# Final group-norm scaling and residual add redistributed over the scalar, GPSIMD and vector engines

A Trainium2 kernel in raw Bass, reviewed for correctness before it was run.

## The reference

~~~python
import numpy as np
import jax
import jax.numpy as jnp
def _softmax(x, axis=-1):
    return jax.nn.softmax(x, axis=axis)
def _gelu(x):
    return jax.nn.gelu(x, approximate=True)
def _silu(x):
    return jax.nn.silu(x)
def _sigmoid(x):
    return jax.nn.sigmoid(x)
def _layernorm(x, axis=-1, eps=1e-05):
    m = jnp.mean(x, axis=axis, keepdims=True)
    v = jnp.var(x, axis=axis, keepdims=True)
    return (x - m) / jnp.sqrt(v + eps)
def _scatter_add(tgt, idx, src, axis=0):
    return tgt.at[idx].add(src)
def _segment_sum(src, seg, n):
    return jax.ops.segment_sum(src, seg, n)
kernel_name = 'mk_conv_preact_d1_conv_nchw256_r4_664ca6'
def setup_inputs(seed: int=0):
    np.random.seed(seed)
    _w = jnp.asarray
    def _rec_inputs():
        import jax
        import jax.numpy as jnp
        _gk = jax.random.key(seed)
        x = -0.0003929 + 0.9999 * jax.random.normal(jax.random.fold_in(_gk, 1), (16, 64, 16, 16), jnp.float32)
        return x
    x = _rec_inputs()
    def _L0_conv_setup():
        import jax, jax.numpy as jnp
        import numpy as np
        HEADS = 8
        DIM_HEAD = 16
        DIM = 64
        HIDDEN = HEADS * DIM_HEAD
        EPS = 1e-05
        def group_norm(x, w, b, groups, eps=EPS):
            B, C, H, W = x.shape
            xg = x.reshape(B, groups, C // groups, H, W)
            mu = xg.mean(axis=(2, 3, 4), keepdims=True)
            var = xg.var(axis=(2, 3, 4), keepdims=True)
            xg = (xg - mu) * jax.lax.rsqrt(var + eps)
            x = xg.reshape(B, C, H, W)
            return x * w[None, :, None, None] + b[None, :, None, None]
        key = jax.random.key(seed)
        ks = jax.random.split(key, 4)
        B, H, W = (16, 16, 16)
        x = jax.random.normal(ks[0], (B, DIM, H, W), dtype=jnp.float32)
        qkv_w = jax.random.normal(ks[1], (3 * HIDDEN, DIM), dtype=jnp.float32) * 0.02
        qkv_b = jnp.zeros((3 * HIDDEN,), dtype=jnp.float32)
        out_w = jax.random.normal(ks[2], (DIM, HIDDEN), dtype=jnp.float32) * 0.02
        out_b = jnp.zeros((DIM,), dtype=jnp.float32)
        gn1_w = jnp.ones((DIM,), dtype=jnp.float32)
        gn1_b = jnp.zeros((DIM,), dtype=jnp.float32)
        gn2_w = jnp.ones((DIM,), dtype=jnp.float32)
        gn2_b = jnp.zeros((DIM,), dtype=jnp.float32)
        return {'x': x, 'gn1_w': gn1_w, 'gn1_b': gn1_b, 'qkv_w': qkv_w, 'qkv_b': qkv_b, 'out_w': out_w, 'out_b': out_b, 'gn2_w': gn2_w, 'gn2_b': gn2_b}
    _L0_conv_all = _L0_conv_setup()
    _L0_conv_in = {k: v for k, v in _L0_conv_all.items() if k in ('gn1_w', 'gn1_b', 'qkv_w', 'qkv_b', 'out_w', 'out_b', 'gn2_w', 'gn2_b')}
    del _L0_conv_all
    return {'x': x, 'L0_conv_gn1_w': _L0_conv_in['gn1_w'], 'L0_conv_gn1_b': _L0_conv_in['gn1_b'], 'L0_conv_qkv_w': _L0_conv_in['qkv_w'], 'L0_conv_qkv_b': _L0_conv_in['qkv_b'], 'L0_conv_out_w': _L0_conv_in['out_w'], 'L0_conv_out_b': _L0_conv_in['out_b'], 'L0_conv_gn2_w': _L0_conv_in['gn2_w'], 'L0_conv_gn2_b': _L0_conv_in['gn2_b']}
def reference(x, L0_conv_gn1_w, L0_conv_gn1_b, L0_conv_qkv_w, L0_conv_qkv_b, L0_conv_out_w, L0_conv_out_b, L0_conv_gn2_w, L0_conv_gn2_b):
    import jax
    import jax.numpy as jnp
    def _L0_conv_ref(x, gn1_w, gn1_b, qkv_w, qkv_b, out_w, out_b, gn2_w, gn2_b):
        import jax, jax.numpy as jnp
        import numpy as np
        HEADS = 8
        DIM_HEAD = 16
        DIM = 64
        HIDDEN = HEADS * DIM_HEAD
        EPS = 1e-05
        def group_norm(x, w, b, groups, eps=EPS):
            B, C, H, W = x.shape
            xg = x.reshape(B, groups, C // groups, H, W)
            mu = xg.mean(axis=(2, 3, 4), keepdims=True)
            var = xg.var(axis=(2, 3, 4), keepdims=True)
            xg = (xg - mu) * jax.lax.rsqrt(var + eps)
            x = xg.reshape(B, C, H, W)
            return x * w[None, :, None, None] + b[None, :, None, None]
        B, C, H, W = x.shape
        n = H * W
        scale = DIM_HEAD ** (-0.5)
        res = x
        xn = group_norm(x, gn1_w, gn1_b, 32)
        qkv = jnp.einsum('oc,bchw->bohw', qkv_w, xn) + qkv_b[None, :, None, None]
        q, k, v = jnp.split(qkv, 3, axis=1)
        q = q.reshape(B, HEADS, DIM_HEAD, n) * scale
        k = k.reshape(B, HEADS, DIM_HEAD, n)
        v = v.reshape(B, HEADS, DIM_HEAD, n)
        q_norm = jax.nn.softmax(q, axis=-1)
        k_norm = jax.nn.softmax(k, axis=-2)
        context = jnp.einsum('bhdn,bhen->bhde', k_norm, v)
        out = jnp.einsum('bhde,bhdn->bhen', context, q_norm)
        out = out.reshape(B, HIDDEN, H, W)
        out = jnp.einsum('oc,bchw->bohw', out_w, out) + out_b[None, :, None, None]
        out = group_norm(out, gn2_w, gn2_b, 1)
        return out + res
    def _gn(v, G=32, eps=1e-05):
        B_, C_, H_, W_ = v.shape
        g = v.reshape(B_, G, C_ // G, H_, W_)
        m = jnp.mean(g, axis=(2, 3, 4), keepdims=True)
        s = jnp.var(g, axis=(2, 3, 4), keepdims=True)
        return ((g - m) / jnp.sqrt(s + eps)).reshape(v.shape)
    def _ln_c(v, eps=1e-06):
        m = jnp.mean(v, axis=1, keepdims=True)
        s = jnp.var(v, axis=1, keepdims=True)
        return (v - m) / jnp.sqrt(s + eps)
    def _ln_t(v, eps=1e-05):
        m = jnp.mean(v, axis=-1, keepdims=True)
        s = jnp.var(v, axis=-1, keepdims=True)
        return (v - m) / jnp.sqrt(s + eps)
    def _to_tokens(v):
        B_, C_, H_, W_ = v.shape
        return v.reshape(B_, C_, H_ * W_).transpose(0, 2, 1)
    def _from_tokens(t, like):
        B_, C_, H_, W_ = like.shape
        return t.transpose(0, 2, 1).reshape(B_, C_, H_, W_)
    x = x + _L0_conv_ref(_gn(x), L0_conv_gn1_w, L0_conv_gn1_b, L0_conv_qkv_w, L0_conv_qkv_b, L0_conv_out_w, L0_conv_out_b, L0_conv_gn2_w, L0_conv_gn2_b)
    return x
_drawn_inputs = setup_inputs
def setup_inputs(seed=0):
    import zlib
    import numpy as np
    out = dict(_drawn_inputs(seed))
    spreads = {'L0_conv_gn1_w': (1.0, 0.6),
     'L0_conv_gn1_b': (0.0, 0.507),
     'L0_conv_qkv_b': (0.0, 0.1),
     'L0_conv_out_b': (0.0, 0.1),
     'L0_conv_gn2_w': (1.0, 0.2),
     'L0_conv_gn2_b': (0.0, 0.1)}
    factors = {'L0_conv_qkv_w': 3.233}
    for name, (base, spread) in spreads.items():
        noise = np.random.default_rng([zlib.crc32(name.encode()), seed]).standard_normal(out[name].shape)
        drawn = base * np.exp(spread * noise) if base else spread * noise
        out[name] = jnp.asarray(drawn.astype(out[name].dtype))
    for name, factor in factors.items():
        out[name] = (out[name] * factor).astype(out[name].dtype)
    return out
~~~

## The kernel before

This version passed the check below.

~~~python
import numpy as np
import concourse.bass as bass
import concourse.mybir as mybir
from contextlib import ExitStack
F32 = mybir.dt.float32
F32R = mybir.dt.float32r
ALU = mybir.AluOpType
ACT = mybir.ActivationFunctionType
AX = mybir.AxisListType
IMAGES, CHANNELS, SIDE = 16, 64, 16
PIX = SIDE * SIDE
HEADS, DIM = 8, 16
HIDDEN = HEADS * DIM
PAIRS = IMAGES // 2
P = 2 * CHANNELS
CHUNKS = PIX // 128
BLOCKS = 2 * CHUNKS
GROUPS = 32
GROUP_CH = CHANNELS // GROUPS
EPS = 1e-5
QSCALE = DIM ** -0.5
GROUPED = ((0, 1), (1, 4), (4, 8))
LAST = len(GROUPED) - 1
DMA = 16
GN1_W, GN1_B, OUT_B, GN2_W, GN2_B, LOW_ROW, PARAMS = range(7)
TILE = 64
TILES = HIDDEN // TILE
CENTER, AVG_IMAGE, MATRICES = slice(0, P), slice(P, 2 * P), 2 * P + TILE
HEAD_MASK = slice(2 * P, 2 * P + TILE)
Q, KV = slice(0, HIDDEN), slice(HIDDEN, 3 * HIDDEN)
FOLDS = CHANNELS + 1
IMAGE_SIZE = CHANNELS * PIX
EARLY = 2
WARM = (7, 4, 7, 4)
def attention_kernel(nc, x, params, weights, b_qkv, matrices, out):
    ctx = ExitStack()
    with ctx:
        def sb(name, shape, dt=F32):
            return ctx.enter_context(nc.sbuf_tensor(name, shape, dt))
        def sem(name):
            return ctx.enter_context(nc.semaphore(name))
        def bank(name, shape):
            return ctx.enter_context(nc.psum_tensor(name, shape, F32))
        x_sb = sb("x_sb", [P, PAIRS, PIX])
        par_avg = sb("par_avg", [P, PARAMS + P])
        par, avg_group = par_avg[:, 0:PARAMS], par_avg[:, PARAMS:PARAMS + P]
        mats = sb("mats", [P, MATRICES])
        w_all = sb("w_all", [P, 3 * HIDDEN + FOLDS])
        w_f, wo_sb = w_all[:, 0:3 * HIDDEN], w_all[:, 3 * HIDDEN:]
        brow = sb("brow", [P, 3 * HIDDEN])
        bhigh = sb("bhigh", [P, 3 * HIDDEN], F32R)
        bsplit = sb("bsplit", [P, 3 * HIDDEN], F32R)
        ones = sb("ones", [P, 128], F32R)
        scales = sb("scales", [P, PIX], F32R)
        xstat = sb("xstat", [P, PAIRS, 6])
        xmv = sb("xmv", [P, PAIRS, 2])
        dev = sb("dev", [P, PAIRS])
        dev2 = sb("dev2", [P, PAIRS])
        gvar = sb("gvar", [P, PAIRS])
        minus_mean_x = sb("minus_mean_x", [P, PAIRS])
        scaled_mean = sb("scaled_mean", [P, PAIRS])
        pow_in = sb("pow_in", [P, 2, PAIRS])
        rstd = sb("rstd", [P, 2, PAIRS])
        minus_half = sb("minus_half", [P, PAIRS])
        coef_a = sb("coef_a", [P, PAIRS])
        mean_a = sb("mean_a", [P, PAIRS])
        coef_b = sb("coef_b", [P, PAIRS])
        coef_p = sb("coef_p", [P, PAIRS])
        mean_r = sb("mean_r", [P, PAIRS])
        rest0 = sb("rest0", [P, PAIRS])
        xn = sb("xn", [P, 2, PIX])
        kmx = sb("kmx", [128, BLOCKS * HEADS])
        ek = sb("ek", [128, 2, BLOCKS * HIDDEN])
        tree = sb("tree", [128, BLOCKS * HEADS, 8])
        tree2 = sb("tree2", [128, BLOCKS * HEADS, 4])
        tree3 = sb("tree3", [128, BLOCKS * HEADS, 2])
        ks = sb("ks", [128, 2, BLOCKS * HEADS])
        rks = sb("rks", [128, BLOCKS * HEADS])
        vs = sb("vs", [128, 2, BLOCKS * HIDDEN])
        nqmax = sb("nqmax", [HIDDEN, 2, 2])
        eq = sb("eq", [HIDDEN, 2, 2, PIX])
        qs = sb("qs", [HIDDEN, 2, 2])
        rq = sb("rq", [HIDDEN, 2, 2])
        ctxm = sb("ctxm", [HIDDEN, 2, TILE])
        fold = sb("fold", [HIDDEN, 2, 2, FOLDS])
        obc = sb("obc", [P, 1])
        nb = sb("nb", [P, 2])
        oc = sb("oc", [P, 2, PIX])
        osq = sb("osq", [P, PIX])
        ssq = sb("ssq", [P, 2])
        ve = sb("ve", [P, 2])
        orstd = sb("orstd", [P, 2])
        coef_o = sb("coef_o", [P, 2])
        skip = sb("skip", [P, PAIRS, PIX])
        res = sb("res", [P, PAIRS, PIX])
        kv_ps = [bank(f"kv_ps{u}", [128, 2, CHUNKS, 2, HEADS, DIM]) for u in range(2)]
        q_ps = bank("q_ps", [128, 2, 2, PIX])
        o_ps = [bank(f"o_ps{u}", [128, 512]) for u in range(2)]
        MEAN, VAR = PIX + 2 * TILE, PIX + 2 * TILE + 1
        AVG, OBC = 512 - 2 * PAIRS, 512 - 2 * PAIRS - 1
        gavg_banks = (o_ps[0], o_ps[1], o_ps[1])
        x_in = [sem(f"x_in{n}") for n in range(len(GROUPED))]
        par_in, mats_in, w_in, b_in = (sem(n) for n in ("par_in", "mats_in", "w_in", "b_in"))
        half_ready, b_zero, ones_ready, scales_ready = sem("half_ready"), sem("b_zero"), sem("ones_ready"), sem("scales_ready")
        w_ready, bhigh_ready, b_ready = sem("w_ready"), sem("bhigh_ready"), sem("b_ready")
        wsum_step, wsum_ready = sem("wsum_step"), sem("wsum_ready")
        obc_ready = sem("obc_ready")
        xstat_ready, xmv_ready, gavg_done = sem("xstat_ready"), sem("xmv_ready"), sem("gavg_done")
        dev_ready, dev2_ready, gvar_ready = sem("dev_ready"), sem("dev2_ready"), sem("gvar_ready")
        mean_x_ready, scaled_ready = sem("mean_x_ready"), sem("scaled_ready")
        pow_ready, rstd_ready, mean_a_ready = sem("pow_ready"), sem("rstd_ready"), sem("mean_a_ready")
        pow0_ready, rstd0_ready, mean_r_ready = sem("pow0_ready"), sem("rstd0_ready"), sem("mean_r_ready")
        coef_ready, rest_ready = sem("coef_ready"), sem("rest_ready")
        xn_ready = [sem(f"xn_ready{u}") for u in range(2)]
        kv_done = [sem(f"kv_done{n}") for n in range(2)]
        q_done = [sem(f"q_done{n}") for n in range(2)]
        kmax_ready, ksub_ready, kexp_ready = sem("kmax_ready"), sem("ksub_ready"), sem("kexp_ready")
        tree_step = sem("tree_step")
        ksum_ready, rks_ready, vs_ready = sem("ksum_ready"), sem("rks_ready"), sem("vs_ready")
        qmax_ready, qexp_ready, rq_ready = sem("qmax_ready"), sem("qexp_ready"), sem("rq_ready")
        ctx_done, ctxm_ready, fold_done, fold_ready = (
            sem("ctx_done"), sem("ctxm_ready"), sem("fold_done"), sem("fold_ready"))
        out_done, nb_ready = sem("out_done"), sem("nb_ready")
        ssq_ready, oc_ready, var_done = sem("ssq_ready"), sem("oc_ready"), sem("var_done")
        ve_ready, gn2_ready, coef_o_ready = sem("ve_ready"), sem("gn2_ready"), sem("coef_o_ready")
        skip_ready, res_ready = sem("skip_ready"), sem("res_ready")
        stored = sem("stored")
        def rows(image):
            return slice(image * CHANNELS, (image + 1) * CHANNELS)
        def folded(image):
            return slice(image * FOLDS, (image + 1) * FOLDS)
        def context_of(r):
            return o_ps[r][:, PIX:PIX + 2 * TILE].rearrange("p (i d) -> p i d", i=2)
        def there(p):
            return 0 <= p < PAIRS
        def wait(eng, semaphore, value):
            if value > 0:
                eng.wait_ge(semaphore, value)
        def group_of(p):
            return next(g for g, (a, b) in enumerate(GROUPED) if p < b)
        def of(tensor, p):
            return tensor[:, p:p + 1]
        block = ctx.enter_context(nc.Block())
        @block.sync
        def _(sp):
            x_pair = x.rearrange("(p b) c n -> p (b c) n", b=2)
            o_pair = out.rearrange("(p b) c n -> p (b c) n", b=2)
            for n, (a, b) in enumerate(GROUPED):
                sp.dma_start(x_sb[:, a:b, :], x_pair[a:b].rearrange("p c n -> c p n")).then_inc(x_in[n], DMA)
                if n == 0:
                    sp.dma_start(w_all[:, 0:3 * HIDDEN + CHANNELS], weights).then_inc(w_in, DMA)
            for p in range(PAIRS):
                sp.wait_ge(res_ready, p + 1)
                sp.dma_start(o_pair[p], res[:, p, :]).then_inc(stored, DMA)
            sp.wait_ge(stored, DMA * PAIRS)
        @block.gpsimd
        def _(pool):
            nc.gpsimd.memset(brow[:], 0.0).then_inc(b_zero, 1)
            nc.gpsimd.memset(minus_half[:], -0.5).then_inc(half_ready, 1)
            nc.gpsimd.memset(scales[:].bitcast(F32), QSCALE).then_inc(scales_ready, 1)
            def group_rstd(g):
                a, b = GROUPED[g]
                pool.wait_ge(pow_ready, g + 1)
                nc.gpsimd.tensor_tensor(rstd[:, 1, a:b], pow_in[:, 1, a:b], minus_half[:, a:b],
                                        ALU.pow).then_inc(rstd_ready, 1)
            def residual_rstd():
                pool.wait_ge(pow0_ready, 1)
                nc.gpsimd.tensor_tensor(rstd[:, 0, :], pow_in[:, 0, :], minus_half[:],
                                        ALU.pow).then_inc(rstd0_ready, 1)
            def key_sums(p):
                if not 0 <= p < PAIRS - 1:
                    return
                r = p % 2
                pool.wait_ge(kexp_ready, p + 1)
                wait(pool, tree_step, 3 * p)
                e = ek[:, r, :].rearrange("p (g d) -> p g d", d=DIM)
                nc.gpsimd.tensor_tensor(tree[:], e[:, :, 0:8], e[:, :, 8:16], ALU.add).then_inc(tree_step, 1)
                pool.wait_ge(tree_step, 3 * p + 1)
                nc.gpsimd.tensor_tensor(tree2[:], tree[:, :, 0:4], tree[:, :, 4:8],
                                        ALU.add).then_inc(tree_step, 1)
                pool.wait_ge(tree_step, 3 * p + 2)
                wait(pool, ksum_ready, p)
                nc.gpsimd.tensor_tensor(tree3[:], tree2[:, :, 0:2], tree2[:, :, 2:4],
                                        ALU.add).then_inc(tree_step, 1)
                pool.wait_ge(tree_step, 3 * p + 3)
                wait(pool, rks_ready, p - 1)
                nc.gpsimd.tensor_tensor(ks[:, r, :], tree3[:, :, 0], tree3[:, :, 1],
                                        ALU.add).then_inc(ksum_ready, 1)
            def gn2_scale(p):
                if not there(p):
                    return
                r = p % 2
                pool.wait_ge(ve_ready, p + 1)
                wait(pool, coef_o_ready, p - 1)
                nc.gpsimd.tensor_tensor(orstd[:, r:r + 1], ve[:, r:r + 1], minus_half[:, 0:1],
                                        ALU.pow).then_inc(gn2_ready, 1)
            def residual(p):
                if not there(p):
                    return
                pool.wait_ge(rest_ready, 1)
                nc.gpsimd.tensor_scalar(skip[:, p, :], x_sb[:, p, :], of(coef_p, p), of(rest0, p),
                                        ALU.mult, ALU.add).then_inc(skip_ready, 1)
            pool.wait_ge(half_ready, 1)
            group_rstd(0)
            group_rstd(1)
            key_sums(0)
            key_sums(1)
            key_sums(2)
            group_rstd(2)
            residual_rstd()
            for i in range(3, PAIRS):
                gn2_scale(i - 3)
                key_sums(i)
                residual(i - 3)
            gn2_scale(PAIRS - 3)
            residual(PAIRS - 3)
            residual(PAIRS - 2)
            residual(PAIRS - 1)
            gn2_scale(PAIRS - 2)
            gn2_scale(PAIRS - 1)
        @block.scalar
        def _(act):
            act.dma_start(par_avg[:], params).then_inc(par_in, DMA)
            act.wait_ge(b_zero, 1)
            act.dma_start(brow[0:97:32, :], b_qkv).then_inc(b_in, DMA)
            act.dma_start(mats[:], matrices).then_inc(mats_in, DMA)
            act.preload_act_table(ACT.Exp)
            def bias_high():
                act.wait_ge(b_in, DMA)
                nc.scalar.activation(bhigh[:], brow[:], ACT.Copy).then_inc(bhigh_ready, 1)
            def affine(p):
                if not EARLY <= p < PAIRS:
                    return
                act.wait_ge(coef_ready, group_of(p) + 1)
                for image in range(2):
                    wait(act, kv_done[image], p - 1)
                    wait(act, q_done[image], p - 1)
                nc.scalar.activation(xn[:, p % 2, :], x_sb[:, p, :], ACT.Identity, bias=of(coef_b, p),
                                     scale=of(coef_a, p)).then_inc(xn_ready[p % 2], 1)
            def key_exp(p):
                if not there(p):
                    return
                r = p % 2
                act.wait_ge(ksub_ready, p + 1)
                nc.scalar.activation(ek[:, r, :], ek[:, r, :], ACT.Exp).then_inc(kexp_ready, 1)
            def query_exp(p):
                if not there(p):
                    return
                r = p % 2
                act.wait_ge(qmax_ready, p + 1)
                wait(act, out_done, p - 1)
                wait(act, rq_ready, p - 1)
                for image in range(2):
                    last = nc.scalar.activation(eq[:, r, image, :], q_ps[:, image, 0, :], ACT.Exp,
                                                bias=nqmax[:, r, image:image + 1],
                                                accum_out=qs[:, r, image:image + 1])
                last.then_inc(qexp_ready, 1)
            def fold_copy(p):
                if not there(p):
                    return
                r = p % 2
                act.wait_ge(fold_done, 2 * TILES * (p + 1))
                act.wait_ge(rq_ready, p + 1)
                wait(act, out_done, p - 1)
                for image in range(2):
                    last = nc.scalar.activation(fold[:, r, image, :], o_ps[r][:, folded(image)],
                                                ACT.Copy, scale=rq[:, r, image:image + 1])
                last.then_inc(fold_ready, 1)
            def squares(p):
                if not there(p):
                    return
                r = p % 2
                act.wait_ge(out_done, p + 1)
                act.wait_ge(nb_ready, p + 1)
                wait(act, var_done, p - 1)
                nc.scalar.activation(osq[:], o_ps[r][:, 0:PIX], ACT.Square, bias=of(nb, r),
                                     accum_out=of(ssq, r)).then_inc(ssq_ready, 1)
            def centred(p):
                if not there(p):
                    return
                r = p % 2
                wait(act, res_ready, p - 1)
                nc.scalar.activation(oc[:, r, :], o_ps[r][:, 0:PIX], ACT.Identity,
                                     bias=of(nb, r)).then_inc(oc_ready, 1)
            bias_high()
            key_exp(0)
            query_exp(0)
            for i in range(1, PAIRS):
                affine(i + 1)
                fold_copy(i - 2)
                key_exp(i)
                squares(i - 2)
                centred(i - 2)
                query_exp(i)
            fold_copy(PAIRS - 2)
            squares(PAIRS - 2)
            centred(PAIRS - 2)
            fold_copy(PAIRS - 1)
            squares(PAIRS - 1)
            centred(PAIRS - 1)
        @block.tensor
        def _(pe):
            def warm_up(count, to):
                for n in range(count):
                    nc.tensor.matmul(to, ones[:], ones[:].unsqueeze(1).broadcast_to([P, 4, 128]),
                                     start=True, stop=True, skip_group_check=True)
            def group_average(g):
                a, b = GROUPED[g]
                pe.wait_ge(xmv_ready, g + 1)
                if g == 2:
                    pe.wait_ge(pow_ready, 2)
                    pe.wait_ge(obc_ready, 1)
                ins = nc.tensor.matmul(gavg_banks[g][:, AVG:AVG + 2 * (b - a)], avg_group,
                                       xmv[:, a:b, :], start=True, stop=True, skip_group_check=True)
                if g == 1:
                    pe.wait_ge(mats_in, DMA)
                    ins = nc.tensor.matmul(gavg_banks[g][:, OBC:OBC + 1], mats[:, CENTER],
                                           par[:, OUT_B:OUT_B + 1], start=True, stop=True,
                                           skip_group_check=True)
                ins.then_inc(gavg_done, 1)
            def bias(p):
                r = p % 2
                wait(pe, vs_ready, p - 1)
                pe.wait_ge(b_ready, 1)
                for image in range(2):
                    nc.tensor.matmul(kv_ps[r][:, image, :, :, :, :], ones[rows(image), :],
                                     bsplit[rows(image), KV].unsqueeze(1).broadcast_to(
                                         [CHANNELS, CHUNKS, 2 * HIDDEN]),
                                     start=True, stop=False, skip_group_check=True)
            def keys_values(p):
                if not there(p):
                    return
                r = p % 2
                pe.wait_ge(xn_ready[r], p // 2 + 1)
                for chunk in range(CHUNKS):
                    for image in range(2):
                        ins = nc.tensor.matmul(kv_ps[r][:, image, chunk, :, :, :],
                                               xn[rows(image), r, chunk * 128:(chunk + 1) * 128],
                                               w_f[rows(image), KV], start=False, stop=(chunk == CHUNKS - 1),
                                               skip_group_check=True)
                        if chunk == CHUNKS - 1:
                            ins.then_inc(kv_done[image], 1)
            def queries(p):
                if not there(p):
                    return
                r = p % 2
                wait(pe, qexp_ready, p)
                pe.wait_ge(b_ready, 1)
                pe.wait_ge(w_ready, 1)
                pe.wait_ge(scales_ready, 1)
                for image in range(2):
                    nc.tensor.matmul(q_ps[:, image, 0, :], bsplit[rows(image), Q], scales[rows(image), 0:PIX],
                                     start=True, stop=False, skip_group_check=True)
                for image in range(2):
                    nc.tensor.matmul(q_ps[:, image, 0, :], w_f[rows(image), Q], xn[rows(image), r, :],
                                     start=False, stop=True, skip_group_check=True).then_inc(q_done[image], 1)
            def context(p):
                if not there(p):
                    return
                r = p % 2
                pe.wait_ge(vs_ready, p + 1)
                wait(pe, ve_ready, p - 1)
                if p < 2:
                    pe.wait_ge(pow_ready, 2 * p + 1)
                for image in range(2):
                    for chunk in range(CHUNKS):
                        for t in range(TILES):
                            part = slice(t * TILE, (t + 1) * TILE)
                            blk = (image * CHUNKS + chunk) * HIDDEN
                            cols = slice(blk + t * TILE, blk + (t + 1) * TILE)
                            ins = nc.tensor.matmul(context_of(r)[part, image, :], vs[:, r, cols], ek[:, r, cols],
                                                   start=(image == 0 and chunk == 0), stop=(chunk == CHUNKS - 1),
                                                   skip_group_check=True)
                            if image == 1 and chunk == CHUNKS - 1:
                                ins.then_inc(ctx_done, 1)
            def folds(p):
                if not there(p):
                    return
                pe.wait_ge(ctxm_ready, p + 1)
                wait(pe, wsum_ready, 1)
                for image in range(2):
                    for t in range(TILES):
                        part = slice(t * TILE, (t + 1) * TILE)
                        nc.tensor.matmul(o_ps[p % 2][part, folded(image)], ctxm[part, image, :], wo_sb[part, :],
                                         start=(image == 0), stop=True,
                                         skip_group_check=True).then_inc(fold_done, 1)
            def means(p):
                if not there(p):
                    return
                r = p % 2
                pe.wait_ge(fold_ready, p + 1)
                for image in range(2):
                    nc.tensor.matmul(o_ps[r][rows(image), MEAN:MEAN + 1],
                                           qs[:, r, image:image + 1].broadcast_to([HIDDEN, CHANNELS]),
                                           fold[:, r, image, CHANNELS:FOLDS], start=True, stop=True,
                                           skip_group_check=True)
            def outputs(p):
                if not there(p):
                    return
                r = p % 2
                pe.wait_ge(fold_ready, p + 1)
                pe.wait_ge(qexp_ready, p + 1)
                for image in range(2):
                    ins = nc.tensor.matmul(o_ps[r][rows(image), 0:PIX], fold[:, r, image, 0:CHANNELS],
                                           eq[:, r, image, :], start=True, stop=True, skip_group_check=True)
                ins.then_inc(out_done, 1)
            def variance(p):
                if not there(p):
                    return
                r = p % 2
                pe.wait_ge(ssq_ready, p + 1)
                pe.wait_ge(oc_ready, p + 1)
                nc.tensor.matmul(o_ps[r][:, VAR:VAR + 1], mats[:, AVG_IMAGE], of(ssq, r),
                                 start=True, stop=True, skip_group_check=True).then_inc(var_done, 1)
            early = kv_ps[1][:, 0, :, :, :, :]
            pe.wait_ge(ones_ready, 1)
            warm_up(WARM[0], early)
            pe.wait_ge(par_in, DMA)
            group_average(0)
            warm_up(WARM[1], early)
            bias(0)
            pe.wait_ge(w_in, DMA)
            keys_values(0)
            group_average(1)
            queries(0)
            warm_up(WARM[2], early)
            bias(1)
            keys_values(1)
            queries(1)
            warm_up(WARM[3], o_ps[0][:])
            for i in range(1, PAIRS + 1):
                folds(i - 2)
                if 2 <= i < PAIRS:
                    queries(i)
                means(i - 2)
                outputs(i - 2)
                if i + 1 < PAIRS:
                    bias(i + 1)
                    keys_values(i + 1)
                variance(i - 2)
                if i == 1:
                    group_average(2)
                context(i - 1)
            folds(PAIRS - 1)
            means(PAIRS - 1)
            outputs(PAIRS - 1)
            variance(PAIRS - 1)
        @block.vector
        def _(dve):
            nc.vector.memset(ones[:].bitcast(F32), 1.0).then_inc(ones_ready, 1)
            def raw_stats(p):
                dve.wait_ge(x_in[group_of(p)], DMA)
                nc.vector.bn_stats(xstat[:, p, :], x_sb[:, p, :]).then_inc(xstat_ready, 1)
            def channel_moments(g):
                a, b = GROUPED[g]
                for p in range(a, b):
                    dve.wait_ge(xstat_ready, p + 1)
                    ins = nc.vector.bn_aggr(xmv[:, p, :], xstat[:, p, :])
                ins.then_inc(xmv_ready, 1)
            def group_variance(g):
                a, b = GROUPED[g]
                avg = gavg_banks[g][:, AVG:AVG + 2 * (b - a)].rearrange("p (a t) -> p a t", t=2)
                dve.wait_ge(gavg_done, g + 1)
                nc.vector.tensor_tensor(dev[:, a:b], xmv[:, a:b, 0], avg[:, :, 0],
                                        ALU.subtract).then_inc(dev_ready, 1)
                nc.vector.tensor_scalar(minus_mean_x[:, a:b], avg[:, :, 0], -1.0, None,
                                        ALU.mult).then_inc(mean_x_ready, 1)
                dve.wait_ge(dev_ready, g + 1)
                if b - a == 1:
                    nc.vector.tensor_scalar(gvar[:, a:b], dev[:, a:b], dev[:, a:b], avg[:, 0, 1:2], ALU.mult,
                                            ALU.add).then_inc(gvar_ready, 1)
                else:
                    nc.vector.tensor_tensor(dev2[:, a:b], dev[:, a:b], dev[:, a:b],
                                            ALU.mult).then_inc(dev2_ready, 1)
                    dve.wait_ge(dev2_ready, g)
                    nc.vector.tensor_tensor(gvar[:, a:b], dev2[:, a:b], avg[:, :, 1],
                                            ALU.add).then_inc(gvar_ready, 1)
                dve.wait_ge(gvar_ready, g + 1)
                nc.vector.tensor_scalar(pow_in[:, 1, a:b], gvar[:, a:b], 1.0 + EPS, EPS * EPS,
                                        ALU.mult, ALU.add).then_inc(pow_ready, 1)
                dve.wait_ge(mean_x_ready, g + 1)
                dve.wait_ge(par_in, DMA)
                nc.vector.tensor_scalar(scaled_mean[:, a:b], minus_mean_x[:, a:b], par[:, GN1_W:GN1_W + 1],
                                        None, ALU.mult).then_inc(scaled_ready, 1)
            def group_coefficients(g):
                a, b = GROUPED[g]
                dve.wait_ge(rstd_ready, g + 1)
                dve.wait_ge(scaled_ready, g + 1)
                if b - a == 1:
                    nc.vector.tensor_scalar(coef_a[:, a:b], rstd[:, 1, a:b], par[:, GN1_W:GN1_W + 1], None,
                                            ALU.mult)
                    nc.vector.tensor_scalar(coef_b[:, a:b], rstd[:, 1, a:b], scaled_mean[:, a:b],
                                            par[:, GN1_B:GN1_B + 1], ALU.mult,
                                            ALU.add).then_inc(coef_ready, 1)
                else:
                    nc.vector.tensor_tensor(mean_a[:, a:b], rstd[:, 1, a:b], scaled_mean[:, a:b],
                                            ALU.mult).then_inc(mean_a_ready, 1)
                    nc.vector.tensor_scalar(coef_a[:, a:b], rstd[:, 1, a:b], par[:, GN1_W:GN1_W + 1], None,
                                            ALU.mult)
                    dve.wait_ge(mean_a_ready, g)
                    nc.vector.tensor_scalar(coef_b[:, a:b], mean_a[:, a:b], par[:, GN1_B:GN1_B + 1], None,
                                            ALU.add).then_inc(coef_ready, 1)
            def residual_variance():
                nc.vector.tensor_scalar(pow_in[:, 0, :], gvar[:], EPS, None, ALU.add).then_inc(pow0_ready, 1)
            def residual_coefficients():
                dve.wait_ge(rstd0_ready, 1)
                nc.vector.tensor_tensor(mean_r[:], rstd[:, 0, :], minus_mean_x[:],
                                        ALU.mult).then_inc(mean_r_ready, 1)
                nc.vector.tensor_scalar(coef_p[:], rstd[:, 0, :], 1.0, None, ALU.add)
                dve.wait_ge(mean_r_ready, 1)
                nc.vector.tensor_scalar(rest0[:], mean_r[:], par[:, GN2_B:GN2_B + 1], None,
                                        ALU.add).then_inc(rest_ready, 1)
            def affine(p):
                dve.wait_ge(coef_ready, group_of(p) + 1)
                nc.vector.tensor_scalar(xn[:, p, :], x_sb[:, p, :], of(coef_a, p), of(coef_b, p), ALU.mult,
                                        ALU.add).then_inc(xn_ready[p], 1)
            def prepare_weights():
                dve.wait_ge(w_in, DMA)
                nc.vector.tensor_scalar(w_f[:, Q], w_f[:, Q], QSCALE, None, ALU.mult).then_inc(w_ready, 1)
            def sum_output_weights():
                nc.vector.tensor_reduce(wo_sb[:, CHANNELS:FOLDS], wo_sb[:, 0:CHANNELS], AX.X,
                                        ALU.add).then_inc(wsum_step, 1)
            def mean_output_weights():
                dve.wait_ge(wsum_step, 1)
                nc.vector.tensor_scalar(wo_sb[:, CHANNELS:FOLDS], wo_sb[:, CHANNELS:FOLDS], 1.0 / IMAGE_SIZE,
                                        None, ALU.mult).then_inc(wsum_ready, 1)
            def prepare_bias():
                dve.wait_ge(bhigh_ready, 1)
                nc.vector.scalar_tensor_tensor(out=bsplit[:], in0=bhigh[:].bitcast(F32),
                                               scalar=par[:, LOW_ROW:LOW_ROW + 1], in1=brow[:],
                                               op0=ALU.mult, op1=ALU.add).then_inc(b_ready, 1)
            def spread(t):
                return t.rearrange("p (b g) -> p b g", b=BLOCKS).unsqueeze(3).broadcast_to(
                    [128, BLOCKS, HEADS, DIM])
            def per_head(t):
                return t.rearrange("p (b g d) -> p b g d", b=BLOCKS, g=HEADS)
            def half_of(p, n):
                return kv_ps[p % 2][:].rearrange("p i c t g d -> p (i c) t g d")[:, :, n, :, :]
            def key_max(p):
                if not there(p):
                    return
                for image in range(2):
                    dve.wait_ge(kv_done[image], p + 1)
                wait(dve, ksub_ready, p)
                nc.vector.tensor_reduce(kmx[:], half_of(p, 0), AX.X, ALU.max).then_inc(kmax_ready, 1)
            def key_shift(p):
                if not there(p):
                    return
                r = p % 2
                dve.wait_ge(kmax_ready, p + 1)
                wait(dve, ctx_done, TILES * (p - 1))
                nc.vector.tensor_tensor(per_head(ek[:, r, :]), half_of(p, 0), spread(kmx[:]),
                                        ALU.subtract).then_inc(ksub_ready, 1)
            def query_max(p):
                if not there(p):
                    return
                for image in range(2):
                    dve.wait_ge(q_done[image], p + 1)
                wait(dve, qexp_ready, p - 1)
                nc.vector.tensor_reduce(nqmax[:, p % 2, :], q_ps[:, :, 0, :], AX.X, ALU.max,
                                        negate=True).then_inc(qmax_ready, 1)
            def key_norm(p):
                if not there(p):
                    return
                dve.wait_ge(ksum_ready, p + 1)
                wait(dve, vs_ready, p)
                nc.vector.reciprocal(rks[:], ks[:, p % 2, :]).then_inc(rks_ready, 1)
            def last_key_sums():
                p = PAIRS - 1
                dve.wait_ge(kexp_ready, p + 1)
                dve.wait_ge(rks_ready, p - 1)
                nc.vector.tensor_reduce(ks[:, p % 2, :], ek[:, p % 2, :].rearrange("p (g d) -> p g d", d=DIM),
                                        AX.X, ALU.add).then_inc(ksum_ready, 1)
            def scale_values(p):
                if not there(p):
                    return
                r = p % 2
                dve.wait_ge(rks_ready, p + 1)
                wait(dve, ctx_done, TILES * (p - 1))
                nc.vector.tensor_tensor(per_head(vs[:, r, :]), half_of(p, 1), spread(rks[:]),
                                        ALU.mult).then_inc(vs_ready, 1)
            def query_norm(p):
                if not there(p):
                    return
                r = p % 2
                dve.wait_ge(qexp_ready, p + 1)
                wait(dve, fold_ready, p - 1)
                nc.vector.reciprocal(rq[:, r, :], qs[:, r, :]).then_inc(rq_ready, 1)
            def mask_context(p):
                if not there(p):
                    return
                r = p % 2
                dve.wait_ge(ctx_done, TILES * (p + 1))
                wait(dve, fold_done, 2 * TILES * p)
                nc.vector.tensor_tensor(ctxm[:], context_of(r),
                                        mats[:, HEAD_MASK].unsqueeze(1).broadcast_to([P, 2, TILE]),
                                        ALU.mult).then_inc(ctxm_ready, 1)
            def output_bias():
                dve.wait_ge(gavg_done, 2)
                nc.vector.tensor_copy(obc[:], gavg_banks[1][:, OBC:OBC + 1]).then_inc(obc_ready, 1)
            def minus_mean(p):
                if not there(p):
                    return
                r = p % 2
                wait(dve, obc_ready, 1)
                dve.wait_ge(out_done, p + 1)
                wait(dve, oc_ready, p - 1)
                nc.vector.tensor_tensor(of(nb, r), obc[:], o_ps[r][:, MEAN:MEAN + 1],
                                        ALU.subtract).then_inc(nb_ready, 1)
            def variance_eps(p):
                if not there(p):
                    return
                r = p % 2
                dve.wait_ge(var_done, p + 1)
                wait(dve, gn2_ready, p - 1)
                nc.vector.tensor_scalar(of(ve, r), o_ps[r][:, VAR:VAR + 1], 1.0 / PIX, EPS, ALU.mult,
                                        ALU.add).then_inc(ve_ready, 1)
            def output_scale(p):
                if not there(p):
                    return
                r = p % 2
                dve.wait_ge(gn2_ready, p + 1)
                nc.vector.tensor_scalar(of(coef_o, r), of(orstd, r), par[:, GN2_W:GN2_W + 1], None,
                                        ALU.mult).then_inc(coef_o_ready, 1)
            def finish(p):
                if not there(p):
                    return
                r = p % 2
                dve.wait_ge(coef_o_ready, p + 1)
                dve.wait_ge(oc_ready, p + 1)
                dve.wait_ge(skip_ready, p + 1)
                nc.vector.scalar_tensor_tensor(out=res[:, p, :], in0=oc[:, r, :], scalar=of(coef_o, r),
                                               in1=skip[:, p, :], op0=ALU.mult,
                                               op1=ALU.add).then_inc(res_ready, 1)
            raw_stats(0)
            channel_moments(0)
            group_variance(0)
            prepare_bias()
            group_coefficients(0)
            affine(0)
            for p in range(1, 4):
                raw_stats(p)
            channel_moments(1)
            prepare_weights()
            key_max(0)
            group_variance(1)
            key_shift(0)
            group_coefficients(1)
            affine(1)
            query_max(0)
            output_bias()
            sum_output_weights()
            raw_stats(4)
            mean_output_weights()
            key_max(1)
            key_shift(1)
            key_norm(0)
            scale_values(0)
            query_max(1)
            for p in range(5, PAIRS):
                raw_stats(p)
            channel_moments(2)
            query_norm(0)
            for i in range(2, PAIRS):
                key_max(i)
                variance_eps(i - 3)
                mask_context(i - 2)
                if i == 3:
                    group_coefficients(2)
                key_shift(i)
                key_norm(i - 1)
                scale_values(i - 1)
                minus_mean(i - 2)
                query_max(i)
                query_norm(i - 1)
                if i == 2:
                    group_variance(2)
                    residual_variance()
                if i == 3:
                    residual_coefficients()
                if i < PAIRS - 1:
                    output_scale(i - 3)
                    finish(i - 3)
            last_key_sums()
            variance_eps(PAIRS - 3)
            key_norm(PAIRS - 1)
            scale_values(PAIRS - 1)
            mask_context(PAIRS - 2)
            output_scale(PAIRS - 4)
            finish(PAIRS - 4)
            minus_mean(PAIRS - 2)
            query_norm(PAIRS - 1)
            mask_context(PAIRS - 1)
            output_scale(PAIRS - 3)
            finish(PAIRS - 3)
            variance_eps(PAIRS - 2)
            minus_mean(PAIRS - 1)
            output_scale(PAIRS - 2)
            finish(PAIRS - 2)
            variance_eps(PAIRS - 1)
            output_scale(PAIRS - 1)
            finish(PAIRS - 1)
def kernel(**inputs):
    import concourse.bacc as bacc
    from concourse.bass_utils import run_bass_kernel_spmd
    arr = {k: np.ascontiguousarray(v) for k, v in inputs.items()}
    c = np.arange(P)
    names = ("gn1_w", "gn1_b", "out_b", "gn2_w", "gn2_b")
    low_row = np.where(c % 64 < 32, 0.0, -1.0).astype(np.float32)
    params = np.stack([np.concatenate([arr["L0_conv_" + n]] * 2) for n in names] + [low_row], axis=1)
    group = (c[:, None] // GROUP_CH == c[None, :] // GROUP_CH) / GROUP_CH
    image = (c[:, None] // CHANNELS == c[None, :] // CHANNELS) / CHANNELS
    heads = c[:, None] % TILE // DIM == c[None, :TILE] // DIM
    matrices = np.concatenate([np.eye(P) - image, image, heads], axis=1).astype(np.float32)
    data = {
        "x": arr["x"].reshape(IMAGES, CHANNELS, PIX),
        "params": np.concatenate([params, group.astype(np.float32)], axis=1),
        "weights": np.concatenate([np.concatenate([arr["L0_conv_qkv_w"].T] * 2), arr["L0_conv_out_w"].T], axis=1),
        "b_qkv": np.stack([arr["L0_conv_qkv_b"]] * 4),
        "matrices": matrices,
    }
    nc = bacc.Bacc("TRN2", target_bir_lowering=False, num_devices=1)
    args = [nc.dram_tensor(n + "_dram", a.shape, mybir.dt.from_np(a.dtype), kind="ExternalInput").ap()
            for n, a in data.items()]
    out = nc.dram_tensor("out_dram", (IMAGES, CHANNELS, PIX), F32, kind="ExternalOutput").ap()
    attention_kernel(nc, *args, out)
    r = run_bass_kernel_spmd(nc, [{n + "_dram": a for n, a in data.items()}], core_ids=[0])
    return r.results[0]["out_dram"].reshape(IMAGES, CHANNELS, SIDE, SIDE)
~~~

## The change

The change takes the per-pair output step off the vector engine. ScalarE applies the second group norm in one activation, using `coef_o` as scale and a new `bias_o = coef_o * nb` as bias. GPSIMD then adds the precomputed `skip`. The centring activation moves one trip later because it now needs the variance, and only the last pair's add stays on the vector engine to shorten the tail.

~~~diff
--- before.py
+++ after.py
@@ -90,8 +90,9 @@
         ssq = sb("ssq", [P, 2])
         ve = sb("ve", [P, 2])
         orstd = sb("orstd", [P, 2])
         coef_o = sb("coef_o", [P, 2])
+        bias_o = sb("bias_o", [P, 2])
         skip = sb("skip", [P, PAIRS, PIX])
         res = sb("res", [P, PAIRS, PIX])
         kv_ps = [bank(f"kv_ps{u}", [128, 2, CHUNKS, 2, HEADS, DIM]) for u in range(2)]
         q_ps = bank("q_ps", [128, 2, 2, PIX])
@@ -122,8 +123,9 @@
             sem("ctx_done"), sem("ctxm_ready"), sem("fold_done"), sem("fold_ready"))
         out_done, nb_ready = sem("out_done"), sem("nb_ready")
         ssq_ready, oc_ready, var_done = sem("ssq_ready"), sem("oc_ready"), sem("var_done")
         ve_ready, gn2_ready, coef_o_ready = sem("ve_ready"), sem("gn2_ready"), sem("coef_o_ready")
+        bias_o_ready = sem("bias_o_ready")
         skip_ready, res_ready = sem("skip_ready"), sem("res_ready")
         stored = sem("stored")
         def rows(image):
             return slice(image * CHANNELS, (image + 1) * CHANNELS)
@@ -193,8 +195,15 @@
                 pool.wait_ge(ve_ready, p + 1)
                 wait(pool, coef_o_ready, p - 1)
                 nc.gpsimd.tensor_tensor(orstd[:, r:r + 1], ve[:, r:r + 1], minus_half[:, 0:1],
                                         ALU.pow).then_inc(gn2_ready, 1)
+            def finish(p):
+                if not there(p):
+                    return
+                pool.wait_ge(oc_ready, p + 1)
+                pool.wait_ge(skip_ready, p + 1)
+                nc.gpsimd.tensor_tensor(res[:, p, :], oc[:, p % 2, :], skip[:, p, :],
+                                        ALU.add).then_inc(res_ready, 1)
             def residual(p):
                 if not there(p):
                     return
                 pool.wait_ge(rest_ready, 1)
@@ -210,15 +219,19 @@
             residual_rstd()
             for i in range(3, PAIRS):
                 gn2_scale(i - 3)
                 key_sums(i)
+                finish(i - 4)
                 residual(i - 3)
             gn2_scale(PAIRS - 3)
             residual(PAIRS - 3)
+            finish(PAIRS - 4)
             residual(PAIRS - 2)
             residual(PAIRS - 1)
             gn2_scale(PAIRS - 2)
+            finish(PAIRS - 3)
             gn2_scale(PAIRS - 1)
+            finish(PAIRS - 2)
         @block.scalar
         def _(act):
             act.dma_start(par_avg[:], params).then_inc(par_in, DMA)
             act.wait_ge(b_zero, 1)
@@ -278,25 +291,28 @@
             def centred(p):
                 if not there(p):
                     return
                 r = p % 2
+                act.wait_ge(bias_o_ready, p + 1)
+                act.wait_ge(coef_o_ready, p + 1)
                 wait(act, res_ready, p - 1)
-                nc.scalar.activation(oc[:, r, :], o_ps[r][:, 0:PIX], ACT.Identity,
-                                     bias=of(nb, r)).then_inc(oc_ready, 1)
+                nc.scalar.activation(oc[:, r, :], o_ps[r][:, 0:PIX], ACT.Identity, bias=of(bias_o, r),
+                                     scale=of(coef_o, r)).then_inc(oc_ready, 1)
             bias_high()
             key_exp(0)
             query_exp(0)
             for i in range(1, PAIRS):
                 affine(i + 1)
                 fold_copy(i - 2)
                 key_exp(i)
                 squares(i - 2)
-                centred(i - 2)
+                centred(i - 3)
                 query_exp(i)
             fold_copy(PAIRS - 2)
+            centred(PAIRS - 3)
             squares(PAIRS - 2)
+            fold_copy(PAIRS - 1)
             centred(PAIRS - 2)
-            fold_copy(PAIRS - 1)
             squares(PAIRS - 1)
             centred(PAIRS - 1)
         @block.tensor
         def _(pe):
@@ -358,9 +374,9 @@
                 if not there(p):
                     return
                 r = p % 2
                 pe.wait_ge(vs_ready, p + 1)
-                wait(pe, ve_ready, p - 1)
+                wait(pe, oc_ready, p - 1)
                 if p < 2:
                     pe.wait_ge(pow_ready, 2 * p + 1)
                 for image in range(2):
                     for chunk in range(CHUNKS):
@@ -408,9 +424,8 @@
                 if not there(p):
                     return
                 r = p % 2
                 pe.wait_ge(ssq_ready, p + 1)
-                pe.wait_ge(oc_ready, p + 1)
                 nc.tensor.matmul(o_ps[r][:, VAR:VAR + 1], mats[:, AVG_IMAGE], of(ssq, r),
                                  start=True, stop=True, skip_group_check=True).then_inc(var_done, 1)
             early = kv_ps[1][:, 0, :, :, :, :]
             pe.wait_ge(ones_ready, 1)
@@ -619,20 +634,20 @@
                 if not there(p):
                     return
                 r = p % 2
                 dve.wait_ge(gn2_ready, p + 1)
+                wait(dve, oc_ready, p - 1)
                 nc.vector.tensor_scalar(of(coef_o, r), of(orstd, r), par[:, GN2_W:GN2_W + 1], None,
                                         ALU.mult).then_inc(coef_o_ready, 1)
-            def finish(p):
-                if not there(p):
-                    return
-                r = p % 2
                 dve.wait_ge(coef_o_ready, p + 1)
+                nc.vector.tensor_tensor(of(bias_o, r), of(coef_o, r), of(nb, r),
+                                        ALU.mult).then_inc(bias_o_ready, 1)
+            def last_finish():
+                p = PAIRS - 1
                 dve.wait_ge(oc_ready, p + 1)
                 dve.wait_ge(skip_ready, p + 1)
-                nc.vector.scalar_tensor_tensor(out=res[:, p, :], in0=oc[:, r, :], scalar=of(coef_o, r),
-                                               in1=skip[:, p, :], op0=ALU.mult,
-                                               op1=ALU.add).then_inc(res_ready, 1)
+                nc.vector.tensor_tensor(res[:, p, :], oc[:, p % 2, :], skip[:, p, :],
+                                        ALU.add).then_inc(res_ready, 1)
             raw_stats(0)
             channel_moments(0)
             group_variance(0)
             prepare_bias()
@@ -670,37 +685,31 @@
                 key_shift(i)
                 key_norm(i - 1)
                 scale_values(i - 1)
                 minus_mean(i - 2)
+                output_scale(i - 3)
                 query_max(i)
                 query_norm(i - 1)
                 if i == 2:
                     group_variance(2)
                     residual_variance()
                 if i == 3:
                     residual_coefficients()
-                if i < PAIRS - 1:
-                    output_scale(i - 3)
-                    finish(i - 3)
             last_key_sums()
             variance_eps(PAIRS - 3)
             key_norm(PAIRS - 1)
             scale_values(PAIRS - 1)
             mask_context(PAIRS - 2)
-            output_scale(PAIRS - 4)
-            finish(PAIRS - 4)
+            output_scale(PAIRS - 3)
             minus_mean(PAIRS - 2)
             query_norm(PAIRS - 1)
             mask_context(PAIRS - 1)
-            output_scale(PAIRS - 3)
-            finish(PAIRS - 3)
             variance_eps(PAIRS - 2)
             minus_mean(PAIRS - 1)
             output_scale(PAIRS - 2)
-            finish(PAIRS - 2)
             variance_eps(PAIRS - 1)
             output_scale(PAIRS - 1)
-            finish(PAIRS - 1)
+            last_finish()
 def kernel(**inputs):
     import concourse.bacc as bacc
     from concourse.bass_utils import run_bass_kernel_spmd
     arr = {k: np.ascontiguousarray(v) for k, v in inputs.items()}
~~~

## The check

The check is the build for the chip, then a run in the instruction-level simulator with its race detector on. The run must end, and the outputs must be finite and agree with the reference within bounds. The ways it can end:

A. it passes
B. a data race: two accesses to the same memory (SBUF, PSUM or DRAM) that nothing orders, a PSUM bank conflict among them
C. a semaphore race: a wait that different increments can meet, or an increment or clear that is not ordered with a wait and can change what the wait sees
D. deadlock or hang: instructions wait on each other for ever, whether the build finds the cycle, the simulator stops, or the run times out
E. NaN or inf turns up in an output or on the way
F. wrong values: finite, but they differ from the reference by more than the check allows
G. a read of memory that was never written or still holds another tile's data, or an access out of bounds
H. the build refuses the kernel: no space, an operand or instruction that the hardware rules do not allow, or a check of the builder such as low-precision accumulation
I. the chip stops the program with an error

## The review, before the run

**`res_ready` and `res` (highest risk).** Before, all eight increments came from VectorE in program order. Now GPSIMD's `finish(0..6)` makes seven and VectorE's `last_finish()` makes the eighth. SP still runs `sp.wait_ge(res_ready, p + 1)` for every pair and then stores `res[:, p, :]`.

For p = 6 the wait needs 7. GPSIMD's seven increments meet it, but so do `finish(0..5)` plus `last_finish()`. The question is whether anything puts `finish(6)` before `last_finish()`.
- `last_finish()` waits for `oc_ready` 8 and `skip_ready` 8. The second comes from `residual(7)`, which GPSIMD runs before `finish(5)`.
- `oc_ready` 8 comes from `centred(7)`, whose wait is `wait(act, res_ready, p - 1)`, that is 6. It covers `finish(5)` only.
- `bias_o_ready` 8 and `coef_o_ready` 8 lead back to `gn2_scale(7)`, which GPSIMD issues before `finish(PAIRS - 2)`.
- `finish(6)` is GPSIMD's last instruction, and only SP waits for 7 on `res_ready`.

So no edge exists. Likely timing hides it. By the Trainium skill's GPSIMD Engine Reference, a two-input op costs about 2.6 cycles per element, so 256 elements take about 0.55 µs. The other path has two small VectorE ops, an activation of 256 columns with two pointer operands (about 0.58 µs by its ScalarE page), then a VectorE add. Values would probably be right, but the increment is still unordered with SP's wait for 7. In the other order, the store of `res[:, 6, :]` could overlap its write.

The older shared semaphores do have this edge. `last_key_sums` follows `key_norm(6)`, which waited for `ksum_ready` 7. ScalarE's `affine(2)` waits for `kv_done` 1, hence for VectorE's first `xn_ready[0]`.

**`oc`.** `centred(p)` reuses the slot of p-2. `res_ready` ≥ p-1 means `finish(p-2)` has read it; VectorE's increment cannot reach these waits early, because it needs `centred(7)`. Safe.

**`coef_o`, `bias_o`.** `wait(dve, oc_ready, p - 1)` protects both slots from `centred(p-2)`. `bias_o` waits for `coef_o_ready`. Safe.

**`nb`.** Its new reader on VectorE is ordered through `nb_ready`, `squares`, `ssq_ready`, `variance`, `var_done`. Reuse in `minus_mean` waits for `oc_ready` p-1, which implies `bias_o(p-2)` was computed. Safe.

**`o_ps`.** `variance(p)` drops its `oc_ready` wait, but `centred(p)` now follows it through `bias_o_ready`. `context(p)` takes `wait(pe, oc_ready, p - 1)`, so `centred(p-2)` and the earlier MEAN and VAR reads are finished before that bank is rewritten. `start=True` on VAR clears bits, not data, so columns 0:256 survive. No bank conflict found.

**Deadlock.** At trip i, `output_scale(i-3)` needs `gn2_scale(i-3)`, at the head of GPSIMD's trip i, which needs `variance_eps(i-3)` earlier on VectorE. `centred(i-3)` then releases `context(i-1)`. In the tail, `centred(5)` releases `context(7)`; `fold_copy(7)` precedes `centred(6)`, so `outputs(7)` and `minus_mean(7)` finish before `output_scale(6)`. `squares(7)` then leads to `variance_eps(7)`, `gn2_scale(7)` and `centred(7)`. No cycle.

**Counts.** `finish` runs for 0..3 in the loop and 4, 5, 6 after it, plus 7 on VectorE: 8. `centred` runs for 0..4 in the loop and 5, 6, 7 after: 8. `output_scale` also runs 8 times.

**Build and numerics.** All operands of GPSIMD's add are SBUF fp32 `[128, 256]`. Pointer scale and bias on Identity already appear in `affine`. `coef_o*o + coef_o*nb` equals the old product up to rounding. `bias_o` is written before it is read.

Least trust: the shared `res_ready` at `last_finish()`, which needs a wait for `res_ready` ≥ `PAIRS - 1` or its own semaphore.

A 10%, B 9%, C 76%, D 2%, E 0.5%, F 1%, G 0.5%, H 0.5%, I 0.5%.

Forecast: C.

## The result

The version failed with a semaphore race.

~~~text
SemaphoreRace: DVE (I-1156) increments semaphore 163:res_ready from 7 to 8 and is not ordered after SP (I-69)'s wait for it >= 7, which can be met by Pool (I-218) (incremented it to 7) and also by this update: on hardware the wait may pass after either.
~~~

## The repair

A later version passed the same check. Against the failing version:

~~~diff
--- before.py
+++ after.py
@@ -126,7 +126,7 @@
         ve_ready, gn2_ready, coef_o_ready = sem("ve_ready"), sem("gn2_ready"), sem("coef_o_ready")
         bias_o_ready = sem("bias_o_ready")
         skip_ready, res_ready = sem("skip_ready"), sem("res_ready")
-        stored = sem("stored")
+        last_res_ready, stored = sem("last_res_ready"), sem("stored")
         def rows(image):
             return slice(image * CHANNELS, (image + 1) * CHANNELS)
         def folded(image):
@@ -152,7 +152,10 @@
                 if n == 0:
                     sp.dma_start(w_all[:, 0:3 * HIDDEN + CHANNELS], weights).then_inc(w_in, DMA)
             for p in range(PAIRS):
-                sp.wait_ge(res_ready, p + 1)
+                if p < PAIRS - 1:
+                    sp.wait_ge(res_ready, p + 1)
+                else:
+                    sp.wait_ge(last_res_ready, 1)
                 sp.dma_start(o_pair[p], res[:, p, :]).then_inc(stored, DMA)
             sp.wait_ge(stored, DMA * PAIRS)
         @block.gpsimd
@@ -646,7 +649,7 @@
                 dve.wait_ge(oc_ready, p + 1)
                 dve.wait_ge(skip_ready, p + 1)
                 nc.vector.tensor_tensor(res[:, p, :], oc[:, p % 2, :], skip[:, p, :],
-                                        ALU.add).then_inc(res_ready, 1)
+                                        ALU.add).then_inc(last_res_ready, 1)
             raw_stats(0)
             channel_moments(0)
             group_variance(0)
~~~

## Which parts matter

Each of these was run through the same check:

- only the part of the repair at lines 129 to 129 (from `stored = sem("stored")`) of the failing version: failed with a semaphore race, as before
- the repair without its part at lines 155 to 155 (from `sp.wait_ge(res_ready, p + 1)`) of the failing version: deadlocked ("DeadlockException: Deadlock detected! / simulate(): machine quiescent with 5 timeline(s) still parked — deadlock: /   core 0 I-1163: parked on SemWait { wait: SyncWait { sync_type: semaphore, id: 97, ant_name: Some("barrier_Pool_Activation_PE_DVE_SP_release"), wait_mode: sem_ge_imm, wait_value: Some(1), wait_reg: None }, receive_overhead_ns: 4 }")
- the repair without its part at lines 649 to 649 (from `ALU.add).then_inc(res_ready, 1)`) of the failing version: failed with a semaphore race, as before

## Why

The fault is that two engines increment `res_ready`, and one wait cannot tell their increments apart. Before the change VectorE made all eight increments, in program order.

After the change GPSIMD's `finish` increments it for pairs 0 to 6. Pairs 0 to 3 come in the loop, 4 from `finish(PAIRS - 4)`, 5 from `finish(PAIRS - 3)` and 6 from `finish(PAIRS - 2)`. VectorE's `last_finish()` makes the eighth increment, for pair 7. SP still runs `sp.wait_ge(res_ready, p + 1)` before each store, so it stores `res[:, 6, :]` once the count is 7.

A count of 7 is meant to say that `finish(6)` is done. It can also come from `finish(0)` to `finish(5)` plus `last_finish()`, unless something orders the last two.
- `last_finish()` waits for `oc_ready` 8 and `skip_ready` 8.
- `skip_ready` 8 comes from `residual(PAIRS - 1)`, which stands before `finish(5)` and `finish(6)` in GPSIMD's code.
- `oc_ready` 8 comes from `centred(7)`. Its `wait(act, res_ready, p - 1)` asks for 6 and so covers `finish(5)`.
- `bias_o_ready` and `coef_o_ready` at 8 lead back to `gn2_scale(PAIRS - 1)`, which stands just before `finish(PAIRS - 2)`.

Every chain therefore stops short of `finish(6)`, the closest one at the GPSIMD instruction just before it. Nothing on VectorE waits for anything that SP does after its loads either. In the simulated run GPSIMD came first ("incremented it to 7") and VectorE then went "from 7 to 8". The tool objects because VectorE's update "is not ordered after" SP's wait and could have met it as well.

The repair gives the last pair its own semaphore.
- `.then_inc(last_res_ready, 1)` in `last_finish()` takes VectorE off `res_ready`. The wait for 7 can then be met only by GPSIMD's seven increments. Without this part the run failed with a semaphore race as before.
- The branch in SP's loop waits on `last_res_ready` for pair 7. Without it the run deadlocked. In code order, SP reaches `sp.wait_ge(res_ready, p + 1)` with p = 7 before its last store and its final wait on `stored`. GPSIMD has by then made its seven increments, and VectorE's last one goes to `last_res_ready`. SP waits for an eighth increment that no instruction makes. This is a missing signal, not a cycle. The tool prints one parked instruction, at a barrier over all five engines. That SP is parked on `res_ready` follows from the code and is not printed.
- The declaration of `last_res_ready` changes nothing alone: that run failed with the race as before. The other two lines need the name.

The repair cures the fault and does not merely silence the check, since each store now waits for a count that only the writer of its slice can produce. `centred` asks `res_ready` for at most 6, so it is unaffected. The new `bias_o`, the later `centred`, and the changed waits in `context` and `variance` are untouched by the repair and passed with it.

The evidence does not settle how often the two increments would swap on hardware. It also does not settle whether the checker would accept one shared semaphore with a VectorE wait for `PAIRS - 1` before `last_finish()` (not run).

## On a chip

It could do harm on a chip: if `last_finish()` completed before `finish(6)`, SP could store `res[:, 6, :]`, images 12 and 13, before or while GPSIMD writes it. This rests on the code, which leaves the two unordered; no chip run is shown. GPSIMD came first in the simulator, and VectorE's path from `gn2_scale(7)` is longer (two small ops, an activation, then the add), so the swap is probably rare.

## The review in hindsight

The review was right in cause and letter. The step that decided it was to follow the eighth increment back to its nearest wait on the same semaphore: "`oc_ready` 8 comes from `centred(7)`, whose wait is `wait(act, res_ready, p - 1)`, that is 6. It covers `finish(5)` only." It also checked the other chains and found that `skip_ready` ends at `residual(7)`, and `bias_o_ready` and `coef_o_ready` at `gn2_scale(7)`, all ahead of `finish(PAIRS - 2)`. Counting eight increments against a highest wait of 8 would have shown nothing wrong.

It also kept timing apart from order. It expected GPSIMD to come first, and the tool confirms that, yet it did not accept that as an edge.

One remedy it offered, "a wait for `res_ready` ≥ `PAIRS - 1`", would by the code forbid the swap, but it is untried against the checker. That wait orders VectorE after GPSIMD's increment, while the message speaks of order after SP's wait. No run shows whether the checker would accept it. The other remedy, "its own semaphore", is what the repair does.

## What to carry to other kernels

When part of a loop's work moves to another engine, list for each semaphore every engine that increments it, not only the total. For each wait at n, ask whether some set of n increments could leave out the one it stands for, and look for a wait that forbids it. A separate semaphore for the second producer removed the question here, but producer and waiter must move together: changing only the increment deadlocked here, and changing only the wait left the race.
